# Eight-layer graph network with degree-weighted aggregation, layer norm and GELU

A Trainium2 kernel in raw Bass, and a series of changes to it. Each change is traced through the code, then its result is given.

The kernel runs eight graph layers over 10000 nodes and 10000 edges, with the edges laid out as 80 tiles of 127 and the node rows padded to 80 tiles of 128. A setup phase makes one-hot tables of the edge endpoints, counts degrees by matmul and runs six lookups of ten chunks each. In a lookup the tensor engine's `look_up` and `sum_up`, the scalar engine's `copy` and the vector engine's `mask` and `take` pass chunks on through `lk_ok`, `lk_ev`, `mk_ok`, `rd_ok` and `fl_ev`. Out-degrees go through `outs_c` to the DRAM table `outs_d`, from which the Pool engine gathers one row per edge into `dtab` once `outs_st` shows 16. After `setup_ok`, each layer gathers node rows, sums them with selection matmuls, multiplies by split weights and applies normalisation and GELU, with counted semaphores ordering the engines.

## The inputs

The reference program's inputs, by name, type and shape:

~~~text
x: float32 [10000, 512]
src: int32 [10000]
dst: int32 [10000]
L0_gnn_Ws: float32 [8, 512, 512]
L0_gnn_bs: float32 [8, 512]
L0_gnn_ln_g: float32 [8, 512]
L0_gnn_ln_b: float32 [8, 512]
~~~

## The kernel

This version passes the check below. Parts that the changes do not touch are left out, as marked.

~~~python
import concourse.bass as bass
from concourse import mybir
from contextlib import ExitStack
N = 10000
E = 10000
D = 512
LAYERS = 8
EPS = 1e-5
P = 128
KB = D // P
ET = P - 1
NE = 80
NR = 80
PADDED = NR * P
GS = 5
UN = 2 * GS
AHEAD = 3
FS = 8
COLS = 8
LEVELS = 3
SETS = LEVELS + 2
ITS_MIN, PAIRS_MIN = 3, 3
PRIME = 8
CT = 8
CE = CT * P
CH = NE // CT
HT = 16
G = 4
LOOKUPS = LEVELS + 3
FLY = 8
f32, f32r, i32, bf16 = mybir.dt.float32, mybir.dt.float32r, mybir.dt.int32, mybir.dt.bfloat16
ALU = mybir.AluOpType
ACT = mybir.ActivationFunctionType
def done(n):
    return n + PRIME
def straight(q):
    return q < CH or q % 3 == 2
def copied(q):
    return sum(not straight(i) for i in range(q))
def copy_no(a):
    return [q for q in range(LOOKUPS * CH) if not straight(q)][a]
def build(nc, x, src, dst, dst_prev, dst_row, Ws, bs, ln_g, ln_b, out):
    hbuf = nc.dram_tensor("h_rows", (PADDED, D), f32).ap()
    outs_d = nc.dram_tensor("out_degrees", (PADDED, COLS), f32).ap()
    ctx = ExitStack()
    with ctx:
        def sb(n, s, d=f32):
            return ctx.enter_context(nc.sbuf_tensor(n, s, d))
        def sem(n):
            return ctx.enter_context(nc.semaphore(n))
        agg_t = sb("agg_t", [P, KB, PADDED])
        w_hi = sb("w_hi", [P, KB, D], f32r)
        w_lo = sb("w_lo", [P, KB, D], f32r)
        w_raw = sb("w_raw", [P, 2, D])
        b_rows = sb("b_rows", [P, D], f32r)
        b_raw = w_raw
        with nc.sbuf_tensor("rows", [P, UN, D], f32) as gathered:
# ... lines 58 to 83 left out
        ps_g = ctx.enter_context(nc.psum_tensor("ps_a", [P, GS, KB, P], f32))
        ps_a = [ps_g[:, i, :, :] for i in range(GS)]
        ps_y = [ctx.enter_context(nc.psum_tensor(f"ps_y{i}", [P, D], f32)) for i in range(2)]
        ps_z = ctx.enter_context(nc.psum_tensor("ps_z", [P, D], f32))
# ... lines 88 to 93 left out
        def view(flat, shape, d):
            if d is not f32:
                flat = flat.bitcast(d)
            if len(shape) == 3:
                flat = flat.rearrange("p (a b) -> p a b", b=shape[2])
            if len(shape) == 4:
                flat = flat.rearrange("p (a b c) -> p a b c", b=shape[2], c=shape[3])
            if len(shape) == 5:
                flat = flat.rearrange("p (a b c d) -> p a b c d", b=shape[2], c=shape[3], d=shape[4])
            return flat
        def words(shape, d):
            size = 1
            for n in shape[1:]:
                size *= n
            return size * (2 if d is bf16 else 4) // 4
        def part(shape, d=f32):
            n = words(shape, d)
            flat = agg_t[:, :, :].rearrange("p k n -> p (k n)")[0:shape[0], Space.at:Space.at + n]
            Space.at += n
            return view(flat, shape, d)
        def lent(home, at, shape, d=f32):
            return view(home[0:shape[0], at:at + words(shape, d)], shape, d)
        w_raw_f = w_raw[:, :, :].rearrange("p a n -> p (a n)")
# ... lines 117 to 138 left out
        deg_h = part([NR, 2, P], bf16)
        flags_b = part([NR, P], bf16)
        only = part([NR, P])
        sets = part([NR, SETS, P])
        cls = part([NR, SETS, P])
        scans = part([NR, SETS, P])
        row_ends = part([NR, SETS])
        row_sums = part([NR, SETS])
        row_past = part([NR, SETS])
        before = part([NR, SETS])
        totals, reach = part([1, SETS]), part([1, SETS])
        rank_i = part([NR, P], i32)
        fidx = part([NR, P])
        rank_h = part([NR, 2, P], bf16)
        dtab = lent(rows_f, 1792, [P, NE, COLS])
        look = part([P, LOOKUPS, NE])
        flag_e = part([P, NE])
        flag_c = part([P, 2, CT], bf16)
        hot_c = part([P, 2, CT // G, NR, G], bf16)
        sets_of = part([P, NE])
        deg_e, root_e, wgt_e = part([P, NE]), part([P, NE]), part([P, NE])
        is_new = part([P, NE])
        keep = part([P, SETS, NE], bf16)
        col_sum, col_scan, pos = [part([P, SETS, NE]) for _ in range(3)]
        target, tile_f, lost = part([P, NE]), part([P, NE]), part([P, NE])
        spot_b = part([P, 2, NE], bf16)
        pieces = part([P, 7, NE], bf16)
        stage = part([P, 2, CE], bf16)
        masked = part([P, 2, CE], bf16)
        got_i = part([P, 4, NE], i32)
        got_w = part([P, 3, NE])
        new_i = part([P, NE], i32)
# ... lines 171 to 192 left out
        GX = 4
# ... lines 194 to 197 left out
        def final_rows(t, n):
            at = t // GX * D
            return agg_t[0:n, t % GX, at:at + D]
# ... lines 201 to 206 left out
        lk_ev = sem("lookup_rows_copied")
        mk_ok = sem("lookup_rows_masked")
        rd_ok = sem("lookup_rows_summed")
        fl_ev = sem("lookup_sums_kept")
        sc_in = sem("flagged_one_hots_made")
        sc_ok = sem("flagged_chunk_added")
        sums_ok = sem("row_sums_made")
        pre_ok = sem("prefix_done")
        fid_ok = sem("final_index_made")
        fidt_ok = sem("final_index_transposed")
        keep_ok = sem("edge_sets_marked")
        place_ok = sem("places_summed")
        outs_ok = sem("out_degrees_made")
        outs_st = sem("out_degrees_stored")
        dg_in = [sem(f"out_degrees_in{k}") for k in range(FLY)]
        deg_ok = sem("degree_products_made")
        root_ok = sem("degree_roots_made")
        put_in = sem("edge_values_made")
        put_ok = sem("edge_values_placed")
        news_ok = sem("new_marks_placed")
        rel_ok = sem("edge_places_summed")
        v_step = sem("vector_steps")
        p_step = sem("pool_setup_steps")
        rows_clear = sem("zero_row_made")
        h_clear = sem("h_cleared")
        prev_in = sem("dst_prev_in")
        tick = sem("pool_ticks")
        setup_ok = sem("setup_done")
# ... lines 235 to 277 left out
        def layer_counts(eng, L):
            own = slice(L, L + 1)
            pairs = eng.value_load(pairs_t[0:1, own], min_val=0, max_val=NR // 2 - PAIRS_MIN) + PAIRS_MIN
            its = eng.value_load(its_t[0:1, own], min_val=0, max_val=NE // UN - ITS_MIN) + ITS_MIN
            pb = eng.value_load(base_p[0:1, own], min_val=0, max_val=LAYERS * NR // 2)
            ib = eng.value_load(base_i[0:1, own], min_val=0, max_val=LAYERS * NE // UN)
            return pairs, its, pb, ib
        def all_tiles(eng):
            last = LAYERS - 1
            pairs = eng.value_load(pairs_t[0:1, last:last + 1], min_val=0, max_val=NR // 2 - PAIRS_MIN) + PAIRS_MIN
            pb = eng.value_load(base_p[0:1, last:last + 1], min_val=0, max_val=LAYERS * NR // 2)
            return pb * 2 + pairs * 2
        FULL = N // P
        TAIL = N - FULL * P
        QUADS = NR // GX
        TILES = [(t, P if t < FULL else TAIL) for t in range(FULL + 1)]
        @block.sync
        def _(sp):
            sp.dma_start(dst_i, dst).then_inc(h_st[1], 16)
            sp.dma_start(src_i, src).then_inc(h_st[0], 16)
            sp.dma_start(prev_i, dst_prev).then_inc(prev_in, 16)
            sp.wait_ge(rows_clear, 1)
            sp.dma_start(hbuf.rearrange("(a p) n -> p a n", p=P),
                         zero_row.unsqueeze(1).to_broadcast([P, NR, D])).then_inc(h_clear, 16)
            sp.wait_ge(h_clear, 16)
            sp.wait_ge(setup_ok, 1)
            counts = layer_counts(sp, 0)
            for L in range(LAYERS):
                pairs, its, pb, ib = counts
                base = pb * 2
                for q in range(KB):
                    sp.wait_ge(w_ok, done(L * KB + q - 1))
                    if q == 0:
                        sp.wait_ge(b_ok, done(L))
                    sp.dma_start(w_raw[:, q % 2, :], Ws[L, q * P:(q + 1) * P, :]).then_inc(raw_in[q % 2], 16)
# ... lines 313 to 331 left out
            def load(q):
                sp.dma_start(agg_t[:, :, bass.ds(q * D, D)],
                             x[bass.ds(q * D, D), :].rearrange("(k p) n -> p k n", p=P)).then_inc(x_in, 16)
            sp.wait_ge(lo_ok, done(base + late + 1))
            sp.sem_inc(sp_tick, 1)
# ... lines 337 to 345 left out
            for k in range(FULL % GX):
                sp.dma_start(agg_t[:, k, at:at + D], x[at + k * P:at + k * P + P, :]).then_inc(x_in, 16)
            sp.dma_start(final_rows(FULL, TAIL), x[FULL * P:N, :]).then_inc(x_in, 16)
            for t, n in TILES:
# ... lines 350 to 353 left out
        def _(pool):
# ... lines 355 to 357 left out
            g.iota(ramp, pattern=[[1, P], [0, G]], base=0, channel_multiplier=0,
                   allow_small_or_imprecise_dtypes=True).then_inc(p_step, 1)
            g.memset(zero_row, 0.0).then_inc(rows_clear, 1)
            g.memset(ident_f, 0.0).then_inc(p_step, 1)
# ... lines 362 to 364 left out
            g.iota(iota_i, pattern=[[1, P]], base=0, channel_multiplier=0).then_inc(p_step, 1)
            pool.wait_ge(p_step, 6)
            g.affine_select(out=ident_f, in_=ident_f, compare_op=ALU.not_equal, fill=1.0, base=0,
                            pattern=[[-1, P]], channel_multiplier=1).then_inc(p_step, 1)
# ... lines 369 to 371 left out
            g.memset(negm[:, :], -1.0).then_inc(p_step, 1)
            pool.wait_ge(p_step, 10)
            g.affine_select(out=negm[:, :], in_=negm[:, :], compare_op=ALU.not_equal, fill=0.0, base=0,
                            pattern=[[0, 1]], channel_multiplier=1).then_inc(p_step, 1)
            g.tensor_copy(ident_b, ident_f).then_inc(p_step, 1)
            g.tensor_copy(before_b, before_p).then_inc(p_step, 1)
            g.tensor_copy(ones_b, ones).then_inc(p_step, 1)
            g.tensor_tensor(upto_b, before_p, ident_f, ALU.add).then_inc(p_step, 1)
            pool.wait_ge(h_st[0], 16)
            pool.wait_ge(outs_st, 16)
            for t in range(NE):
                if t >= FLY:
                    pool.wait_ge(dg_in[t % FLY], 16 * (t // FLY))
                pool.wait_ge(mk_ok, t // 2 + 1)
                g.indirect_dma_start(out=dtab[:, t, :], out_offset=None, in_=outs_d[:, :],
                                     in_offset=bass.IndirectOffsetOnAxis(ap=src_i[:, t:t + 1], axis=0))\
                 .then_inc(dg_in[t % FLY], 16)
            pool.wait_ge(setup_ok, 1)
            def sum_stage(L, table, its, ib):
                with pool.Fori(0, its) as group:
                    i = ib * UN + group * UN
                    for k in range(UN):
                        if k % GS == 0:
                            pool.wait_ge(ix_ok, ib * 2 + group * 2 + (L * 2 + k // GS + 1))
                            pool.sem_inc(tick, 1)
                            pool.wait_ge(agg_ok, done(i + k - GS))
                            pool.sem_inc(tick, 1)
                        g.indirect_dma_start(out=rows[:, k, :], out_offset=None, in_=table[:, :],
                                             in_offset=bass.IndirectOffsetOnAxis(ap=slot[:, k:k + 1], axis=0))\
                         .then_inc(g_in[k], 16)
            def low(j, c, k):
                pool.wait_ge(hi_ok, done(j + 1))
                pool.sem_inc(tick, 1)
                g.tensor_tensor(s_lo[:, k, :, :], agg_t[:, :, bass.ds(c * P, P)], s_hi[:, k, :, :].bitcast(f32),
                                ALU.subtract).then_inc(lo_ok, 1)
            def inverse(j, k):
                pool.wait_ge(mv_ok, done(j + 1))
                pool.sem_inc(tick, 1)
                g.tensor_scalar(var[:, k:k + 1], mv[:, k, 1:2], EPS, None, ALU.add).then_inc(var_ok, 1)
                pool.wait_ge(var_ok, done(j + 1))
                g.tensor_tensor(rstd[:, k:k + 1], var[:, k:k + 1], mhalf[:, :], ALU.pow).then_inc(rs_ok, 1)
            def w_stage(pairs, pb):
                base, nb = pb * 2, pairs * 2
                low(base, 0, 0)
                low(base + 1, 1, 1)
                with pool.Fori(0, pairs - 1) as pair:
                    c = pair * 2
                    for k in range(2):
                        low(base + c + k + 2, c + k + 2, k)
                        inverse(base + c + k, k)
                inverse(base + nb - 2, 0)
                inverse(base + nb - 1, 1)
            def stored(n):
                for k in range(2):
                    pool.wait_ge(h_st[k], 16 + n * 8)
                    pool.sem_inc(tick, 1)
            counts = layer_counts(pool, 0)
# ... lines 429 to 438 left out
            def gather(t, n):
                if t >= FS:
                    pool.wait_ge(f_sum, t - FS + 1)
                g.indirect_dma_start(out=rows[0:n, t % FS, :], out_offset=None, in_=hbuf[:, :],
                                     in_offset=bass.IndirectOffsetOnAxis(ap=idx_f[0:n, t:t + 1], axis=0))\
                 .then_inc(hf_in[t % FS], 16)
            for t, n in TILES[0:FS]:
                gather(t, n)
            for q in range(QUADS):
                for t, n in TILES[q * GX + FS:q * GX + FS + GX]:
                    gather(t, n)
                own = slice(q % 2 * GX, q % 2 * GX + len(TILES[q * GX:q * GX + GX]))
                pool.wait_ge(f_ve, q + 1)
                g.tensor_tensor(f_rstd[:, own], f_var[:, own], mhalf[:, :].to_broadcast([P, own.stop - own.start]),
                                ALU.pow).then_inc(f_rs, 1)
        @block.vector
        def _(dve):
# ... lines 456 to 459 left out
            def link(ins):
                steps[0] += 1
                ins.then_inc(v_step, 1)
                dve.wait_ge(v_step, steps[0])
# ... lines 464 to 470 left out
            v.memset(row_past, 0.0).then_inc(v_step, 1)
            v.memset(outs_c, 0.0).then_inc(v_step, 1)
            steps[0] += 9
            dve.wait_ge(v_step, steps[0])
            for arrived, ends_i, n in ((h_st[1], dst_i, 2), (h_st[0], src_i, 0)):
# ... lines 476 to 478 left out
                link(v.tensor_copy(hilo[:, n:n + 2, :], hilo_i[:, n:n + 2, :]))
            def packed(values):
                return values.rearrange("p (a b) -> p a b", b=G)
            dve.wait_ge(p_step, 1)
# ... lines 483 to 492 left out
            v.memset(ones_r, 1.0).then_inc(v_step, 1)
            v.tensor_scalar(valid, node_i, float(N), None, ALU.is_lt).then_inc(v_step, 1)
            steps[0] += 3
            dve.wait_ge(prev_in, 16)
# ... lines 497 to 502 left out
            link(v.tensor_copy(deg_i, ins))
            link(v.tensor_scalar(rank_i, deg_i, P - 1, None, ALU.bitwise_and))
            link(v.tensor_copy(deg_h[:, 0, :], rank_i))
            link(v.tensor_scalar(deg_i, deg_i, 7, None, ALU.logical_shift_right))
            link(v.tensor_copy(deg_h[:, 1, :], deg_i))
            link(v.scalar_tensor_tensor(sets[:, SETS - 1, :], ins, 0.0, valid, ALU.is_gt, ALU.mult))
            dve.wait_ge(hist_ok, 2)
            link(v.tensor_copy(outs, ps_z[0:NR, 0:P]))
            link(v.scalar_tensor_tensor(only, outs, 0.0, valid, ALU.is_gt, ALU.mult))
            v.scalar_tensor_tensor(flags_b, only, float(P), deg_h[:, 0, :], ALU.mult, ALU.add).then_inc(val_ok, 1)
            v.tensor_copy(outs_c[:, :, 0], outs).then_inc(outs_ok, 1)
            link(v.tensor_tensor(sets[:, SETS - 2, :], only, sets[:, SETS - 1, :], ALU.mult))
            def mask(q):
                n, c = divmod(q, CH)
                low = dst_lo_t if n <= LEVELS else src_lo_t
                own = slice(c * CE, c * CE + CE)
                if straight(q):
                    dve.wait_ge(lk_ok, q + 1)
                    seen = ps_l[q % 2]
                else:
                    dve.wait_ge(lk_ev, copied(q) + 1)
                    seen = stage[:, copied(q) % 2, :]
                if q >= 2:
                    dve.wait_ge(rd_ok, q - 1)
                v.tensor_tensor(masked[:, q % 2, :], seen, low[:, own], ALU.mult).then_inc(mk_ok, 1)
            def take(q):
                n, c = divmod(q, CH)
                own = slice(c * CT, c * CT + CT)
                dve.wait_ge(rd_ok, q + 1)
                if n < LEVELS:
                    link(v.tensor_scalar(flag_c[:, q % 2, :], ps_r[q % 2][:, 0:CT], float(P), None, ALU.is_ge))
                v.tensor_copy(look[:, n, own], ps_r[q % 2][:, 0:CT]).then_inc(fl_ev, 1)
                if n < LEVELS:
                    if q >= 2:
                        dve.wait_ge(sc_ok, q - 1)
                    form = [P, CT // G, NR, G]
                    v.tensor_tensor(hot_c[:, q % 2, :, :, :], src_hi[:, c * CT // G:(c + 1) * CT // G, :, :],
                                    packed(flag_c[:, q % 2, :]).unsqueeze(2).to_broadcast(form), ALU.mult)\
                     .then_inc(sc_in, 1)
            def lookup(n):
                for q in range(n * CH, n * CH + CH):
                    mask(q)
                    if q > n * CH:
                        take(q - 1)
                take(n * CH + CH - 1)
            dve.wait_ge(turned, 2 * CH)
            for lev in range(LEVELS):
                lookup(lev)
                dve.wait_ge(sc_ok, lev * CH + CH)
                link(v.scalar_tensor_tensor(only, ps_y[1][0:NR, 0:P], 0.0, valid, ALU.is_gt, ALU.mult))
                if lev == 0:
                    v.scalar_tensor_tensor(flags_b, only, float(P), deg_h[:, 1, :], ALU.mult, ALU.add)\
                     .then_inc(val_ok, 1)
                else:
                    v.tensor_scalar(flags_b, only, float(P), None, ALU.mult).then_inc(val_ok, 1)
                link(v.tensor_tensor(sets[:, SETS - 3 - lev, :], only, sets[:, SETS - 1, :], ALU.mult))
            flat = "p a b -> p (a b)"
# ... lines 560 to 566 left out
            dve.wait_ge(pre_ok, 2)
            link(v.tensor_tensor(before, ps_y[1][0:NR, 0:SETS], row_past, ALU.subtract))
            link(v.tensor_copy(totals, ps_y[1][0:1, 8:8 + SETS]))
            link(v.tensor_tensor(scans, scans, before.unsqueeze(2).to_broadcast([NR, SETS, P]), ALU.add))
            link(v.tensor_tensor(scans, scans, cls, ALU.mult))
            link(v.tensor_reduce(fidx, scans.rearrange("p a b -> p b a"), mybir.AxisListType.X, ALU.add))
            v.engine_nop().then_inc(fid_ok, 1)
            link(v.tensor_copy(rank_i, fidx))
            link(v.tensor_scalar(deg_i, rank_i, 7, None, ALU.logical_shift_right))
            link(v.tensor_scalar(rank_i, rank_i, P - 1, None, ALU.bitwise_and))
            v.tensor_copy(rank_h[:, 0, :], deg_i).then_inc(val_ok, 1)
            v.tensor_copy(rank_h[:, 1, :], rank_i).then_inc(val_ok, 1)
            link(v.tensor_tensor_scan(reach, ones_r[0:1, 0:SETS], totals, 0.0, ALU.mult, ALU.add))
            dve.wait_ge(fidt_ok, 1)
            link(v.tensor_copy(idx_f[:, :], ps_y[1][:, P:P + NR]))
            lookup(LEVELS)
            for n in range(LEVELS + 1):
                link(v.scalar_tensor_tensor(sets_of, look[:, n, :], float(P), sets_of, ALU.is_ge, ALU.add))
            for n in range(SETS):
                link(v.tensor_scalar(keep[:, n, :], sets_of, float(SETS - n), None, ALU.is_equal))
            v.engine_nop().then_inc(keep_ok, 1)
            for n in range(2):
                link(v.tensor_scalar(flag_e, look[:, n, :], float(P), float(-P), ALU.is_ge, ALU.mult))
                link(v.tensor_tensor(look[:, n, :], look[:, n, :], flag_e, ALU.add))
            link(v.scalar_tensor_tensor(deg_e, look[:, 1, :], float(P), look[:, 0, :], ALU.mult, ALU.add))
            dve.wait_ge(place_ok, 2)
            cols = SETS * NE
# ... lines 594 to 632 left out
            for k in range(FLY):
                dve.wait_ge(dg_in[k], 16 * (NE // FLY))
            link(v.tensor_tensor(deg_e, deg_e, dtab[:, :, 0], ALU.mult))
            v.tensor_scalar(deg_e, deg_e, 1.0, None, ALU.max).then_inc(deg_ok, 1)
            dve.wait_ge(root_ok, 1)
            link(v.reciprocal(root_e, root_e))
            link(v.tensor_tensor(wgt_e, deg_e, root_e, ALU.mult))
            link(v.tensor_tensor(wgt_e, wgt_e, root_e, ALU.mult))
            link(v.tensor_scalar(wgt_e, wgt_e, -0.5, 1.5, ALU.mult, ALU.add))
            link(v.tensor_tensor(wgt_e, wgt_e, root_e, ALU.mult))
            for n in range(3):
                link(v.tensor_copy(pieces[:, 4 + n, :], wgt_e))
                if n < 2:
                    link(v.tensor_tensor(wgt_e, wgt_e, pieces[:, 4 + n, :], ALU.subtract))
            lookup(LEVELS + 1)
            lookup(LEVELS + 2)
            for n in range(2):
                link(v.tensor_copy(pieces[:, 2 + n, :], look[:, LEVELS + 1 + n, :]))
            for c in range(CH):
                k = c % 2
                if c >= 2:
                    dve.wait_ge(put_ok, c - 1)
                own = slice(c * CT, c * CT + CT)
                packs = slice(k * CT // G, (k + 1) * CT // G)
                for hot, n, digits in ((put_lo, 1, P), (put_hi, 0, NR)):
                    form = [P, CT // G, digits, G]
                    v.tensor_tensor(hot[:, packs, :, :], ramp[:, 0:digits, :].unsqueeze(1).to_broadcast(form),
                                    packed(spot_b[:, n, own]).unsqueeze(2).to_broadcast(form), ALU.is_equal)\
                     .then_inc(v_step, 1)
                steps[0] += 2
                dve.wait_ge(v_step, steps[0])
                for h in range(CT // G):
                    form = [P, 7, NR, G]
                    mine = slice(c * CT + h * G, c * CT + h * G + G)
                    v.tensor_tensor(put_v[:, packs.start + h, :, :, :],
                                    put_hi[:, packs.start + h, :, :].unsqueeze(1).to_broadcast(form),
                                    pieces[:, :, mine].unsqueeze(2).to_broadcast(form), ALU.mult)\
                     .then_inc(put_in, 1)
            dve.wait_ge(put_ok, CH)
            link(v.tensor_copy(got_i.rearrange(flat), ps_f[0][:, 0:4 * NE]))
            link(v.tensor_scalar(new_i, got_i[:, 1, :], 1, None, ALU.bitwise_and))
            v.tensor_copy(new_b, new_i).then_inc(news_ok, 1)
            link(v.tensor_copy(got_w.rearrange(flat), ps_f[1][:, 0:3 * NE]))
            link(v.tensor_scalar(got_i[:, 1, :], got_i[:, 1, :], 1, None, ALU.logical_shift_right))
# ... lines 677 to 688 left out
            def select(i, k):
                v.tensor_scalar(sel[:, k % GS, :], iota[:, :], rel[:, bass.ds(i, 1)], wgt[:, bass.ds(i, 1)],
                                ALU.is_equal, ALU.mult).then_inc(sel_ok, 1)
            def indices(L, t, half):
                table = idx_h if L > 0 else idx_now
                v.tensor_copy(slot[:, half * GS:half * GS + GS], table[:, bass.ds(t, GS)]).then_inc(ix_ok, 1)
            def first_tiles(L):
                for half in range(2):
                    indices(L, half * GS, half)
                for k in range(AHEAD):
                    select(k, k)
            def zero_tail(nb):
                v.tensor_copy(agg_t[:, :, bass.ds((nb - 2) * P, 2 * P)],
                              zcol[:, :].unsqueeze(2).to_broadcast([P, KB, 2 * P])).then_inc(v_tail, 1)
            def sum_stage(L, its, pb, ib, nb):
                base = pb * 2
                dve.wait_ge(lo_ok, done(base))
                dve.sem_inc(dve_tick, 1)
                zero_tail(nb)
                v.memset(agg_t[:, :, 0:1], 0.0).then_inc(zero_ok, 1)
                def tiles(first, end):
                    with dve.Fori(first, end) as group:
                        t = group * UN
                        i = ib * UN + t
                        for k in range(UN):
                            r0 = dve.value_load(q0[0:1, bass.ds(t + k, 1)], min_val=0, max_val=N + 1)
                            dve.wait_ge(agg_ok, done(i + k + 1))
                            select(t + k + AHEAD, k + AHEAD)
                            dve.wait_ge(edge_ok, done(i + k))
                            dve.sem_inc(dve_tick, 1)
                            dve.wait_ge(ev_ok, done(i + k + 1))
                            col = agg_t[:, :, bass.ds(r0, 1)]
                            v.tensor_tensor(col, ps_a[k % GS][:, :, 0:1], col, ALU.add).then_inc(edge_ok, 1)
                            if k % GS == GS - 1:
                                indices(L, t + k // GS * GS + UN, k // GS)
                for q in range(KB):
                    if q % 2 == 0:
                        tiles(q // 2, q // 2 + 1)
                    if q == 0:
                        dve.wait_ge(y_ok, done(base))
                        dve.sem_inc(dve_tick, 1)
                    dve.wait_ge(raw_in[q % 2], (L * 2 + q // 2 + 1) * 16)
                    dve.sem_inc(dve_tick, 1)
                    v.tensor_copy(w_hi[:, q, :], w_raw[:, q % 2, :]).then_inc(wh_ok, 1)
                    dve.wait_ge(wh_ok, L * KB + q + 1)
                    v.tensor_tensor(w_lo[:, q, :], w_raw[:, q % 2, :], w_hi[:, q, :].bitcast(f32), ALU.subtract)\
                     .then_inc(w_ok, 1)
                dve.wait_ge(b_in, (L + 1) * 16)
                dve.sem_inc(dve_tick, 1)
                v.tensor_copy(b_rows[0:2, :], b_raw[0:2, 0, :]).then_inc(bh_ok, 1)
                dve.wait_ge(bh_ok, L + 1)
                v.scalar_tensor_tensor(b_rows[0:2, :], b_rows[0:2, :].bitcast(f32), negm[:, :], b_raw[0:2, 0, :],
                                       ALU.mult, ALU.add).then_inc(b_ok, 1)
                tiles(2, its)
                if L + 1 < LAYERS:
                    dve.wait_ge(ix_ok, ib * 2 + its * 2 + (L * 2 + 2))
                    dve.wait_ge(sel_ok, ib * UN + its * UN + (L + 1) * AHEAD)
                    dve.sem_inc(dve_tick, 1)
                    first_tiles(L + 1)
# ... lines 748 to 758 left out
            def scale(j, k):
                dve.wait_ge(t_ok, done(j + 1))
                dve.sem_inc(dve_tick, 1)
                dve.wait_ge(rs_ok, done(j + 1))
                v.scalar_tensor_tensor(ps_t[k], ps_t[k], rstd[:, k:k + 1], bet,
                                       ALU.mult, ALU.add).then_inc(u_ok, 1)
# ... lines 765 to 786 left out
            def add(t, n):
                dve.wait_ge(hf_in[t % FS], 16 * (t // FS + 1))
                own = final_rows(t, n)
                v.tensor_tensor(own, own, rows[0:n, t % FS, :], ALU.add).then_inc(f_sum, 1)
            def spread(t, n):
                dve.wait_ge(f_sum, t + 1)
                v.bn_stats(f_stats[0:n, t % FS, :], final_rows(t, n)).then_inc(f_st, 1)
            def mean(t, n):
                dve.wait_ge(f_st, t + 1)
                v.bn_aggr(f_mean[0:n, t % FS, :], f_stats[0:n, t % FS, :]).then_inc(f_mv, 1)
            def shift(q):
                own = slice(q % 2 * GX, q % 2 * GX + len(TILES[q * GX:q * GX + GX]))
                dve.wait_ge(f_rs, q + 1)
                v.scalar_tensor_tensor(f_shift[:, own], f_mean[:, own, 0], -1.0, f_rstd[:, own],
                                       ALU.mult, ALU.mult).then_inc(f_sh, 1)
# ... lines 802 to 812 left out
            shift(QUADS - 2)
            shift(QUADS - 1)
        @block.scalar
        def _(act):
            a = nc.scalar
            for s in (ev_ok, hi_ok, h_ok):
                act.sem_inc(s, PRIME)
            for n in range(2 * CH):
                u, table = n // 2, (dst_hi_t, dst_lo_t)[n % 2]
                rows_n = (NR, P)[n % 2]
                act.wait_ge(turn_ok, n + 1)
                a.activation(table[:, u * CE:u * CE + CE], ps_l[n % 2][0:rows_n, :], ACT.Copy).then_inc(turned, 1)
            act.wait_ge(outs_ok, 1)
            act.dma_start(outs_d.rearrange("(a b) c -> a b c", b=P), outs_c).then_inc(outs_st, 16)
            def copy(q):
                c = copied(q)
                act.wait_ge(lk_ok, q + 1)
                if c >= 2:
                    act.wait_ge(mk_ok, copy_no(c - 2) + 1)
                a.activation(stage[:, c % 2, :], ps_l[q % 2], ACT.Copy).then_inc(lk_ev, 1)
            def turn(m):
                table = (src_hi_t, src_lo_t)[m % 2]
                rows_n = (NR, P)[m % 2]
                act.wait_ge(sturn_ok, m + 1)
                a.activation(table[:, m // 2 * D:m // 2 * D + D], ps_z[0:rows_n, :], ACT.Copy).then_inc(sturned, 1)
            for q in range((LEVELS + 1) * CH):
                if not straight(q):
                    copy(q)
                turn(q)
            act.wait_ge(deg_ok, 1)
            a.activation(root_e, deg_e, ACT.Sqrt).then_inc(root_ok, 1)
            for q in range((LEVELS + 1) * CH, LOOKUPS * CH):
                if not straight(q):
                    copy(q)
            act.preload_act_table(ACT.Gelu)
            def hold(s, n):
                act.wait_ge(s, n)
                act.sem_inc(act_tick, 1)
            act.wait_ge(setup_ok, 1)
            def sum_stage(L, its, pb, ib):
                hold(lo_ok, done(pb * 2))
                act.wait_ge(v_tail, L + 1)
                act.wait_ge(zero_ok, L + 1)
                with act.Fori(0, its) as group:
                    t = group * UN
                    for k in range(UN):
                        i = ib * UN + t
                        r0 = act.value_load(q0[0:1, bass.ds(t + k, 1)], min_val=0, max_val=N + 1)
                        hold(agg_ok, done(i + k + 1))
                        hold(ev_ok, done(i + k))
                        a.activation(agg_t[:, :, bass.ds(r0 + 1, P - 1)], ps_a[k % GS][:, :, 1:P], ACT.Copy)\
                         .then_inc(ev_ok, 1)
            def high(j, c, k):
                hold(y_ok, done(j - 1))
                a.activation(s_hi[:, k, :, :], agg_t[:, :, bass.ds(c * P, P)], ACT.Copy).then_inc(hi_ok, 1)
            def gelu(j, j_pair, k, last, at):
                hold(u_ok, done(j + 1))
                hold(h_st[k], j_pair * 8 + 16)
                a.activation(made[k], ps_t[k], ACT.Gelu).then_inc(h_ok, 1)
                if last:
                    hold(h_ok, done(j + 1))
                    act.dma_start(hbuf[at, :], made[k]).then_inc(h_st[k], 16)
            def w_stage(L, pairs, its, pb, ib):
                base, nb = pb * 2, pairs * 2
# ... lines 877 to 898 left out
            def add_eps(q):
                last = min(q * GX + GX, len(TILES))
                own = slice(q % 2 * GX, q % 2 * GX + last - q * GX)
                act.wait_ge(f_mv, last)
                a.activation(f_var[:, own], f_mean[:, own, 1], ACT.Copy, bias=EPS).then_inc(f_ve, 1)
            def result(q):
                act.wait_ge(f_sh, q + 1)
                for t, n in TILES[q * GX:q * GX + GX]:
                    k, own = t % FS, final_rows(t, n)
                    a.activation(own, own, ACT.Identity, bias=f_shift[0:n, k:k + 1], scale=f_rstd[0:n, k:k + 1])\
                     .then_inc(f_o, 1)
# ... lines 910 to 915 left out
        def _(pe):
            mm = nc.tensor.matmul
            for s in (agg_ok, y_ok):
                pe.sem_inc(s, PRIME)
            def count(c, high, low, acc, ready):
                pe.wait_ge(hot_ok, ready + 2 * c + 2)
                for t in range(c * HT, c * HT + HT):
                    m = mm(acc[0:NR, 0:P], high[:, t // G, :, t % G], low[:, t // G, :, t % G], start=t == 0, stop=t == NE - 1)
                if c == NE // HT - 1:
                    m.then_inc(hist_ok, 1)
            def turn_dst(u):
                for k, (hot, rows_n) in enumerate(((dst_hi, NR), (dst_lo, P))):
                    if u > 0:
                        pe.wait_ge(turned, 2 * u + k - 1)
                    for j in range(CT):
                        m = mm(ps_l[k][0:rows_n, j * P:j * P + P], hot[:, (u * CT + j) // G, :, j % G], ident_b,
                               start=True, stop=True)
                    m.then_inc(turn_ok, 1)
            def turn_src(m_no):
                hot, rows_n = ((src_hi, NR), (src_lo, P))[m_no % 2]
                if m_no > 0:
                    pe.wait_ge(sturned, m_no)
                for j in range(KB):
                    m = mm(ps_z[0:rows_n, j * P:j * P + P], hot[:, m_no // 2, :, j], ident_b,
                           start=True, stop=True)
                m.then_inc(sturn_ok, 1)
            pe.wait_ge(p_step, 15)
            for c in range(NE // HT):
                count(c, dst_hi, dst_lo, ps_y[1], 0)
                turn_dst(c)
            for c in range(NE // HT):
                count(c, src_hi, src_lo, ps_z, 2 * (NE // HT))
                turn_dst(NE // HT + c)
            def look_up(q):
                n, c = divmod(q, CH)
                values = flags_b if n <= LEVELS else rank_h[:, n - LEVELS - 1, :]
                high = dst_hi_t if n <= LEVELS else src_hi_t
                if q < 2:
                    pe.wait_ge(turned, 2 * CH)
                elif straight(q - 2):
                    pe.wait_ge(mk_ok, q - 1)
                else:
                    pe.wait_ge(lk_ev, copied(q - 2) + 1)
                if c == 0:
                    pe.wait_ge(val_ok, n + 1)
                if q == (LEVELS + 1) * CH:
                    pe.wait_ge(sturned, (LEVELS + 1) * CH)
                for h in range(2):
                    m = mm(ps_l[q % 2][:, h * D:h * D + D], values,
                           high[:, c * CE + h * D:c * CE + h * D + D], start=True, stop=True)
                m.then_inc(lk_ok, 1)
            def sum_up(q):
                pe.wait_ge(mk_ok, q + 1)
                if q >= 2:
                    pe.wait_ge(fl_ev, q - 1)
                for j in range(CT):
                    m = mm(ps_r[q % 2][:, j:j + 1], masked[:, q % 2, j * P:j * P + P], ones_b[:, 0:1],
                           start=True, stop=True)
                m.then_inc(rd_ok, 1)
            def add_up(q):
                pe.wait_ge(sc_in, q + 1)
                for j in range(CT):
                    t = q % CH * CT + j
                    m = mm(ps_y[1][0:NR, 0:P], hot_c[:, q % 2, j // G, :, j % G], src_lo[:, t // G, :, t % G],
                           start=t == 0, stop=t == NE - 1)
                m.then_inc(sc_ok, 1)
            def lookup(n, between=None):
                first = n * CH
                look_up(first)
                look_up(first + 1)
                if between is not None:
                    between()
                for q in range(first, first + CH):
                    sum_up(q)
                    if q + 2 < first + CH:
                        look_up(q + 2)
                    if n <= LEVELS:
                        turn_src(q)
                    if n < LEVELS and q > first:
                        add_up(q - 1)
                if n < LEVELS:
                    add_up(first + CH - 1)
            def ranks():
                pe.wait_ge(sums_ok, 1)
                mm(ps_y[1][0:NR, 0:SETS], before_p[0:NR, 0:NR], row_sums, start=True, stop=False)
                mm(ps_y[1][0:NR, 0:SETS], ones[0:NR, 0:NR], row_past, start=False, stop=True).then_inc(pre_ok, 1)
                mm(ps_y[1][0:1, 8:8 + SETS], ones[0:NR, 0:1], row_sums, start=True, stop=True).then_inc(pre_ok, 1)
                pe.wait_ge(fid_ok, 1)
                nc.tensor.transpose(ps_y[1][:, P:P + NR], fidx, ident_f[0:NR, 0:NR]).then_inc(fidt_ok, 1)
            def places():
                pe.wait_ge(keep_ok, 1)
                marks = keep.rearrange("p a b -> p (a b)")
                mm(ps_y[1][:, 0:SETS * NE], before_b, marks, start=True, stop=True).then_inc(place_ok, 1)
                mm(ps_z[:, 0:SETS * NE], ones_b, marks, start=True, stop=True).then_inc(place_ok, 1)
            for lev in range(LEVELS):
                lookup(lev)
            lookup(LEVELS, ranks)
            lookup(LEVELS + 1, places)
            lookup(LEVELS + 2)
            for c in range(CH):
                k = c % 2
                for j in range(CT):
                    t, pack = c * CT + j, (k * CT + j) // G
                    if j % G == 0:
                        pe.wait_ge(put_in, t // G + 1)
                    mm(ps_f[0][:, 0:4 * NE].rearrange("p (a b) -> p a b", b=NE), put_lo[:, pack, :, j % G],
                       put_v[:, pack, 0:4, :, j % G], start=t == 0, stop=t == NE - 1)
                    m = mm(ps_f[1][:, 0:3 * NE].rearrange("p (a b) -> p a b", b=NE), put_lo[:, pack, :, j % G],
                           put_v[:, pack, 4:7, :, j % G], start=t == 0, stop=t == NE - 1)
                m.then_inc(put_ok, 1)
            pe.wait_ge(news_ok, 1)
            mm(ps_f[2][:, 0:NE], upto_b, new_b, start=True, stop=True)
            mm(ps_f[3][0:1, 0:NE], ones_b[:, 0:1], new_b, start=True, stop=True).then_inc(rel_ok, 1)
            pe.wait_ge(setup_ok, 1)
            def sum_stage(L, its, ib):
                with pe.Fori(0, its) as group:
                    for k in range(UN):
                        i = ib * UN + group * UN
                        pe.wait_ge(sel_ok, i + (L * AHEAD + k + 1))
                        pe.sem_inc(pe_tick, 1)
                        pe.wait_ge(g_in[k], (ib + group + 1) * 16)
                        pe.sem_inc(pe_tick, 1)
                        for b in range(KB):
                            m = mm(ps_a[k % GS][:, b, :], rows[:, k, b * P:(b + 1) * P], sel[:, k % GS, :],
                                   start=True, stop=True)
                        m.then_inc(agg_ok, 1)
# ... lines 1042 to 1071 left out
def kernel(x, src, dst, L0_gnn_Ws, L0_gnn_bs, L0_gnn_ln_g, L0_gnn_ln_b):
# ... lines 1073 to 1075 left out
    def tiles(e):
        flat = np.full(NE * ET, N, e.dtype)
        flat[:E] = e
        laid = np.full((P, NE), N, e.dtype)
        laid[:ET] = flat.reshape(NE, ET).T
        return laid
# ... lines 1082 to 1087 left out
    args = [nc.dram_tensor(k, v.shape, mybir.dt.from_np(v.dtype), kind="ExternalInput").ap()
            for k, v in arrays.items()]
    args.append(nc.dram_tensor("out_0", (N, D), f32, kind="ExternalOutput").ap())
# ... lines 1091 to 1093 left out
~~~

## The check

Each version is built for the chip and then run in the instruction-level simulator with its race detector on. The run must end, and the outputs must be finite and agree with the reference within bounds. A version can fail by a data race (a PSUM bank conflict among them), a semaphore race, a deadlock, NaN or inf, wrong values, a read of memory that it has not written, or a refusal by the build. The simulator fills memory that was never written with NaN and refuses most reads of bytes that still belong to an earlier tile.

## Change 1, to the kernel above

~~~diff
--- before.py
+++ after.py
@@ -296,7 +296,12 @@
             sp.dma_start(dst_i, dst).then_inc(h_st[1], 16)
             sp.dma_start(src_i, src).then_inc(h_st[0], 16)
             sp.dma_start(prev_i, dst_prev).then_inc(prev_in, 16)
+            sp.wait_ge(outs_ok, 1)
+            sp.dma_start(outs_d.rearrange("(a b) c -> a b c", b=P), outs_c).then_inc(outs_st, 16)
+            sp.wait_ge(outs_st, 16)
             sp.wait_ge(rows_clear, 1)
+            for k in range(FLY):
+                sp.wait_ge(dg_in[k], 16 * (NE // FLY))
             sp.dma_start(hbuf.rearrange("(a p) n -> p a n", p=P),
                          zero_row.unsqueeze(1).to_broadcast([P, NR, D])).then_inc(h_clear, 16)
             sp.wait_ge(h_clear, 16)
@@ -835,10 +840,13 @@
                 rows_n = (NR, P)[m % 2]
                 act.wait_ge(sturn_ok, m + 1)
                 a.activation(table[:, m // 2 * D:m // 2 * D + D], ps_z[0:rows_n, :], ACT.Copy).then_inc(sturned, 1)
-            for q in range((LEVELS + 1) * CH):
-                if not straight(q):
-                    copy(q)
-                turn(q)
+            for lev in range(LEVELS + 1):
+                first, end = lev * CH, lev * CH + CH
+                for q in range(first, end):
+                    for m in range(first if q == first else q + 2, min(q + 3, end)):
+                        if not straight(m):
+                            copy(m)
+                    turn(q)
             act.wait_ge(deg_ok, 1)
             a.activation(root_e, deg_e, ACT.Sqrt).then_inc(root_ok, 1)
             for q in range((LEVELS + 1) * CH, LOOKUPS * CH):
~~~

The change adds to the sync engine a store of `outs_c` to `outs_d` and waits on `dg_in` before the `hbuf` clear, and lets the scalar engine's `copy` calls run ahead of `turn`. Two things are to be checked: whether every write of `outs_d` has landed before the gathers into `dtab` read it, and whether the new `copy`/`turn` order agrees with the order of `look_up` and `turn_src`.

The scalar engine still runs `act.dma_start(outs_d.rearrange("(a b) c -> a b c", b=P), outs_c).then_inc(outs_st, 16)`, and the sync engine now issues the same transfer of the same 80 x 128 x 8 words. Each is preceded by a wait for `outs_ok` at 1, which one vector instruction raises. The scalar engine has no wait on `outs_st`. The stores sit on two queues, and the Trainium skill's page "DMA: Bandwidth & Descriptors" gives only a waited completion semaphore as an order between DMAs. The two writes of `outs_d` are unordered.

The shared count is a second fault. Together the stores add 32, so `pool.wait_ge(outs_st, 16)` can pass with eight engines done with both stores and eight with neither, and a chip could gather unwritten rows. It is met later: it takes increments of both stores, and those of the second land only after that store's issue, where the two writes already meet.

The tensor engine issues `look_up(q + 2)` before `turn_src(q)`, matching `copy(q + 2)` before `turn(q)`. That order holds; the two stores race.

Verdict: it fails with a data race.

Result: the version failed with a data race.

~~~text
RaceCondition: Single-core race (core 0)
WRITE(out_degrees) without proper synchronization with prior op WRITE(out_degrees) that updates out_degrees_stored to 16, but this WRITE only waited on out_degrees_stored >= 0. Both are SDMA packets (numbered per (queue, engine) ring, over the whole run, in the order their producers registered them): prior is packets on HWDGE queue of SP (qSPDynamicHW) engines 0,1,2,3,4,5,6,7,8,9,10,11,12,13,14,15 (#3 on engine 0); current is packets on HWDGE queue of Activation (qActDynamicHW) engines 0,1,2,3,4,5,6,7,8,9,10,11,12,13,14,15 (#0 on engine 0): different DMA queues, and nothing but a waited semaph [cut]
[cut]
~~~

## Change 2, to the kernel above

~~~diff
--- before.py
+++ after.py
@@ -26,7 +26,8 @@
 CH = NE // CT
 HT = 16
 G = 4
-LOOKUPS = LEVELS + 3
+LOOKUPS = LEVELS + 2
+HALF = CH // 2
 FLY = 8
 f32, f32r, i32, bf16 = mybir.dt.float32, mybir.dt.float32r, mybir.dt.int32, mybir.dt.bfloat16
 ALU = mybir.AluOpType
@@ -42,6 +43,7 @@
 def build(nc, x, src, dst, dst_prev, dst_row, Ws, bs, ln_g, ln_b, out):
     hbuf = nc.dram_tensor("h_rows", (PADDED, D), f32).ap()
     outs_d = nc.dram_tensor("out_degrees", (PADDED, COLS), f32).ap()
+    ranks_d = nc.dram_tensor("node_ranks", (PADDED, COLS), f32).ap()
     ctx = ExitStack()
     with ctx:
         def sb(n, s, d=f32):
@@ -151,6 +153,7 @@
         fidx = part([NR, P])
         rank_h = part([NR, 2, P], bf16)
         dtab = lent(rows_f, 1792, [P, NE, COLS])
+        rtab = lent(rows_f, 1792 + NE * COLS, [P, NE // 2, COLS])
         look = part([P, LOOKUPS, NE])
         flag_e = part([P, NE])
         flag_c = part([P, 2, CT], bf16)
@@ -219,6 +222,8 @@
         outs_ok = sem("out_degrees_made")
         outs_st = sem("out_degrees_stored")
         dg_in = [sem(f"out_degrees_in{k}") for k in range(FLY)]
+        rk_ok = sem("ranks_laid_out")
+        rk_st = sem("ranks_stored")
         deg_ok = sem("degree_products_made")
         root_ok = sem("degree_roots_made")
         put_in = sem("edge_values_made")
@@ -382,9 +387,17 @@
             for t in range(NE):
                 if t >= FLY:
                     pool.wait_ge(dg_in[t % FLY], 16 * (t // FLY))
-                pool.wait_ge(mk_ok, t // 2 + 1)
+                pool.wait_ge(mk_ok, t // 3 + 1)
                 g.indirect_dma_start(out=dtab[:, t, :], out_offset=None, in_=outs_d[:, :],
                                      in_offset=bass.IndirectOffsetOnAxis(ap=src_i[:, t:t + 1], axis=0))\
+                 .then_inc(dg_in[t % FLY], 16)
+            pool.wait_ge(rk_st, 16)
+            for u in range(NE // 2):
+                t = NE + u
+                pool.wait_ge(dg_in[t % FLY], 16 * (t // FLY))
+                pool.wait_ge(mk_ok, LEVELS * CH + u // 2 + 1)
+                g.indirect_dma_start(out=rtab[:, u, :], out_offset=None, in_=ranks_d[:, :],
+                                     in_offset=bass.IndirectOffsetOnAxis(ap=src_i[:, NE // 2 + u:NE // 2 + u + 1], axis=0))\
                  .then_inc(dg_in[t % FLY], 16)
             pool.wait_ge(setup_ok, 1)
             def sum_stage(L, table, its, ib):
@@ -515,7 +528,8 @@
             def mask(q):
                 n, c = divmod(q, CH)
                 low = dst_lo_t if n <= LEVELS else src_lo_t
-                own = slice(c * CE, c * CE + CE)
+                at = (c if n <= LEVELS else c % HALF) * CE
+                own = slice(at, at + CE)
                 if straight(q):
                     dve.wait_ge(lk_ok, q + 1)
                     seen = ps_l[q % 2]
@@ -576,6 +590,7 @@
             link(v.tensor_scalar(rank_i, rank_i, P - 1, None, ALU.bitwise_and))
             v.tensor_copy(rank_h[:, 0, :], deg_i).then_inc(val_ok, 1)
             v.tensor_copy(rank_h[:, 1, :], rank_i).then_inc(val_ok, 1)
+            v.tensor_copy(outs_c[:, :, 0], fidx).then_inc(rk_ok, 1)
             link(v.tensor_tensor_scan(reach, ones_r[0:1, 0:SETS], totals, 0.0, ALU.mult, ALU.add))
             dve.wait_ge(fidt_ok, 1)
             link(v.tensor_copy(idx_f[:, :], ps_y[1][:, P:P + NR]))
@@ -645,9 +660,15 @@
                 if n < 2:
                     link(v.tensor_tensor(wgt_e, wgt_e, pieces[:, 4 + n, :], ALU.subtract))
             lookup(LEVELS + 1)
-            lookup(LEVELS + 2)
             for n in range(2):
-                link(v.tensor_copy(pieces[:, 2 + n, :], look[:, LEVELS + 1 + n, :]))
+                link(v.tensor_copy(pieces[:, 2 + n, 0:NE // 2],
+                                   look[:, LEVELS + 1, n * NE // 2:(n + 1) * NE // 2]))
+            for k in range(FLY):
+                dve.wait_ge(dg_in[k], 16 * ((NE + NE // 2) // FLY))
+            link(v.tensor_copy(new_i[:, 0:NE // 2], rtab[:, :, 0]))
+            link(v.tensor_scalar(got_i[:, 0, 0:NE // 2], new_i[:, 0:NE // 2], 7, None, ALU.logical_shift_right))
+            link(v.tensor_scalar(got_i[:, 1, 0:NE // 2], new_i[:, 0:NE // 2], P - 1, None, ALU.bitwise_and))
+            link(v.tensor_copy(pieces[:, 2:4, NE // 2:NE], got_i[:, 0:2, 0:NE // 2]))
             for c in range(CH):
                 k = c % 2
                 if c >= 2:
@@ -836,6 +857,9 @@
                 act.wait_ge(sturn_ok, m + 1)
                 a.activation(table[:, m // 2 * D:m // 2 * D + D], ps_z[0:rows_n, :], ACT.Copy).then_inc(sturned, 1)
             for q in range((LEVELS + 1) * CH):
+                if q == LEVELS * CH:
+                    act.wait_ge(rk_ok, 1)
+                    act.dma_start(ranks_d.rearrange("(a b) c -> a b c", b=P), outs_c).then_inc(rk_st, 16)
                 if not straight(q):
                     copy(q)
                 turn(q)
@@ -948,8 +972,9 @@
                 turn_dst(NE // HT + c)
             def look_up(q):
                 n, c = divmod(q, CH)
-                values = flags_b if n <= LEVELS else rank_h[:, n - LEVELS - 1, :]
+                values = flags_b if n <= LEVELS else rank_h[:, c // HALF, :]
                 high = dst_hi_t if n <= LEVELS else src_hi_t
+                at = (c if n <= LEVELS else c % HALF) * CE
                 if q < 2:
                     pe.wait_ge(turned, 2 * CH)
                 elif straight(q - 2):
@@ -958,11 +983,13 @@
                     pe.wait_ge(lk_ev, copied(q - 2) + 1)
                 if c == 0:
                     pe.wait_ge(val_ok, n + 1)
+                if n > LEVELS and c == HALF:
+                    pe.wait_ge(val_ok, n + 2)
                 if q == (LEVELS + 1) * CH:
                     pe.wait_ge(sturned, (LEVELS + 1) * CH)
                 for h in range(2):
                     m = mm(ps_l[q % 2][:, h * D:h * D + D], values,
-                           high[:, c * CE + h * D:c * CE + h * D + D], start=True, stop=True)
+                           high[:, at + h * D:at + h * D + D], start=True, stop=True)
                 m.then_inc(lk_ok, 1)
             def sum_up(q):
                 pe.wait_ge(mk_ok, q + 1)
@@ -1011,7 +1038,6 @@
                 lookup(lev)
             lookup(LEVELS, ranks)
             lookup(LEVELS + 1, places)
-            lookup(LEVELS + 2)
             for c in range(CH):
                 k = c % 2
                 for j in range(CT):
~~~

The change replaces half of the two rank lookups with gathers from a new table `ranks_d`, stored from `outs_c`, and folds the remaining halves into one lookup. Two things are to be checked: whether the store to `outs_d` has finished reading `outs_c` before `fidx` is copied into it, and whether each half-lookup pairs the right part of `rank_h` with the right columns of `src_hi_t` and `src_lo_t`.

The scalar engine's store into `outs_d` reads all of `outs_c`, and ahead of the copy of `fidx` its reading is known to be over only when `outs_st` shows 16. Among the printed lines only `pool.wait_ge(outs_st, 16)` waits for that count. The vector engine comes to `v.tensor_copy(outs_c[:, :, 0], fidx).then_inc(rk_ok, 1)` through waits on `turned`, `lk_ok`, `lk_ev`, `rd_ok`, `sc_ok`, `pre_ok` and its own `v_step`. An `lk_ev` count shows that the scalar engine has issued the store, since the copies follow it in that queue, but not that the transfer has ended. `dg_in`, which does follow the Pool wait, is waited for only further down, before the product into `deg_e`.

In the rank lookup `c // HALF` picks digit 0 for chunks 0 to 4 and digit 1 for 5 to 9, and `c % HALF` gives columns 0 to 5119 to both `look_up` and `mask`. That pairing holds.

The copy of `fidx` writes every eighth word of `outs_c` with nothing ordering it behind the store's read. That is a data race, and a chip could store ranks as degrees.

Verdict: it fails with a data race.

Result: the version failed with a data race.

~~~text
RaceCondition: Single-core race (core 0)
WRITE(rows) without proper synchronization with prior op READ(rows) that updates out_degrees_stored to 16, but this WRITE only waited on out_degrees_stored >= 0. The prior op is SDMA packets on HWDGE queue of Activation (qActDynamicHW) engines 0,1,2,3,4,5,6,7,8,9,10,11,12,13,14,15 (#0 on engine 0).
Prior Instruction I-13190 : ACT DMACopy wait:S[out_degrees_made]>=1 out=[dt.float32@out_degrees_set:[[1024, 80], [1, 1024]]] in=[dt.float32@rows_set+768:[[5120, 80], [1, 1024]]] queue=qActDynamicHW mode=Copy oob_is_err=True cce_op=AluOpType.bypass single_packet=False ant_dge_precooked=True  update:S[out_degrees_stored]+=16
Current Instruction I-4033 : DVE TensorCopy out=[dt.float32@rows_set+768:[[5120, 80], [8, 128]]] in=[dt.float32@agg_t_set+5038:[[40960, 80], [1, 128]]]  update:S[ranks_laid_out]++1
~~~

## Change 3, to the kernel above

~~~diff
--- before.py
+++ after.py
@@ -26,7 +26,8 @@
 CH = NE // CT
 HT = 16
 G = 4
-LOOKUPS = LEVELS + 3
+LOOKUPS = LEVELS + 2
+HALF = CH // 2
 FLY = 8
 f32, f32r, i32, bf16 = mybir.dt.float32, mybir.dt.float32r, mybir.dt.int32, mybir.dt.bfloat16
 ALU = mybir.AluOpType
@@ -42,6 +43,7 @@
 def build(nc, x, src, dst, dst_prev, dst_row, Ws, bs, ln_g, ln_b, out):
     hbuf = nc.dram_tensor("h_rows", (PADDED, D), f32).ap()
     outs_d = nc.dram_tensor("out_degrees", (PADDED, COLS), f32).ap()
+    ranks_d = nc.dram_tensor("node_ranks", (PADDED, COLS), f32).ap()
     ctx = ExitStack()
     with ctx:
         def sb(n, s, d=f32):
@@ -151,6 +153,7 @@
         fidx = part([NR, P])
         rank_h = part([NR, 2, P], bf16)
         dtab = lent(rows_f, 1792, [P, NE, COLS])
+        rtab = lent(rows_f, 1792 + NE * COLS, [P, NE // 2, COLS])
         look = part([P, LOOKUPS, NE])
         flag_e = part([P, NE])
         flag_c = part([P, 2, CT], bf16)
@@ -219,6 +222,8 @@
         outs_ok = sem("out_degrees_made")
         outs_st = sem("out_degrees_stored")
         dg_in = [sem(f"out_degrees_in{k}") for k in range(FLY)]
+        rk_ok = sem("ranks_laid_out")
+        rk_st = sem("ranks_stored")
         deg_ok = sem("degree_products_made")
         root_ok = sem("degree_roots_made")
         put_in = sem("edge_values_made")
@@ -382,9 +387,17 @@
             for t in range(NE):
                 if t >= FLY:
                     pool.wait_ge(dg_in[t % FLY], 16 * (t // FLY))
-                pool.wait_ge(mk_ok, t // 2 + 1)
+                pool.wait_ge(mk_ok, t // 3 + 1)
                 g.indirect_dma_start(out=dtab[:, t, :], out_offset=None, in_=outs_d[:, :],
                                      in_offset=bass.IndirectOffsetOnAxis(ap=src_i[:, t:t + 1], axis=0))\
+                 .then_inc(dg_in[t % FLY], 16)
+            pool.wait_ge(rk_st, 16)
+            for u in range(NE // 2):
+                t = NE + u
+                pool.wait_ge(dg_in[t % FLY], 16 * (t // FLY))
+                pool.wait_ge(mk_ok, LEVELS * CH + u // 2 + 1)
+                g.indirect_dma_start(out=rtab[:, u, :], out_offset=None, in_=ranks_d[:, :],
+                                     in_offset=bass.IndirectOffsetOnAxis(ap=src_i[:, NE // 2 + u:NE // 2 + u + 1], axis=0))\
                  .then_inc(dg_in[t % FLY], 16)
             pool.wait_ge(setup_ok, 1)
             def sum_stage(L, table, its, ib):
@@ -515,7 +528,8 @@
             def mask(q):
                 n, c = divmod(q, CH)
                 low = dst_lo_t if n <= LEVELS else src_lo_t
-                own = slice(c * CE, c * CE + CE)
+                at = (c if n <= LEVELS else c % HALF) * CE
+                own = slice(at, at + CE)
                 if straight(q):
                     dve.wait_ge(lk_ok, q + 1)
                     seen = ps_l[q % 2]
@@ -576,6 +590,8 @@
             link(v.tensor_scalar(rank_i, rank_i, P - 1, None, ALU.bitwise_and))
             v.tensor_copy(rank_h[:, 0, :], deg_i).then_inc(val_ok, 1)
             v.tensor_copy(rank_h[:, 1, :], rank_i).then_inc(val_ok, 1)
+            dve.wait_ge(outs_st, 16)
+            v.tensor_copy(outs_c[:, :, 0], fidx).then_inc(rk_ok, 1)
             link(v.tensor_tensor_scan(reach, ones_r[0:1, 0:SETS], totals, 0.0, ALU.mult, ALU.add))
             dve.wait_ge(fidt_ok, 1)
             link(v.tensor_copy(idx_f[:, :], ps_y[1][:, P:P + NR]))
@@ -645,9 +661,15 @@
                 if n < 2:
                     link(v.tensor_tensor(wgt_e, wgt_e, pieces[:, 4 + n, :], ALU.subtract))
             lookup(LEVELS + 1)
-            lookup(LEVELS + 2)
             for n in range(2):
-                link(v.tensor_copy(pieces[:, 2 + n, :], look[:, LEVELS + 1 + n, :]))
+                link(v.tensor_copy(pieces[:, 2 + n, 0:NE // 2],
+                                   look[:, LEVELS + 1, n * NE // 2:(n + 1) * NE // 2]))
+            for k in range(FLY):
+                dve.wait_ge(dg_in[k], 16 * ((NE + NE // 2) // FLY))
+            link(v.tensor_copy(new_i[:, 0:NE // 2], rtab[:, :, 0]))
+            link(v.tensor_scalar(got_i[:, 0, 0:NE // 2], new_i[:, 0:NE // 2], 7, None, ALU.logical_shift_right))
+            link(v.tensor_scalar(got_i[:, 1, 0:NE // 2], new_i[:, 0:NE // 2], P - 1, None, ALU.bitwise_and))
+            link(v.tensor_copy(pieces[:, 2:4, NE // 2:NE], got_i[:, 0:2, 0:NE // 2]))
             for c in range(CH):
                 k = c % 2
                 if c >= 2:
@@ -836,6 +858,9 @@
                 act.wait_ge(sturn_ok, m + 1)
                 a.activation(table[:, m // 2 * D:m // 2 * D + D], ps_z[0:rows_n, :], ACT.Copy).then_inc(sturned, 1)
             for q in range((LEVELS + 1) * CH):
+                if q == LEVELS * CH:
+                    act.wait_ge(rk_ok, 1)
+                    act.dma_start(ranks_d.rearrange("(a b) c -> a b c", b=P), outs_c).then_inc(rk_st, 16)
                 if not straight(q):
                     copy(q)
                 turn(q)
@@ -948,8 +973,9 @@
                 turn_dst(NE // HT + c)
             def look_up(q):
                 n, c = divmod(q, CH)
-                values = flags_b if n <= LEVELS else rank_h[:, n - LEVELS - 1, :]
+                values = flags_b if n <= LEVELS else rank_h[:, c // HALF, :]
                 high = dst_hi_t if n <= LEVELS else src_hi_t
+                at = (c if n <= LEVELS else c % HALF) * CE
                 if q < 2:
                     pe.wait_ge(turned, 2 * CH)
                 elif straight(q - 2):
@@ -958,11 +984,13 @@
                     pe.wait_ge(lk_ev, copied(q - 2) + 1)
                 if c == 0:
                     pe.wait_ge(val_ok, n + 1)
+                if n > LEVELS and c == HALF:
+                    pe.wait_ge(val_ok, n + 2)
                 if q == (LEVELS + 1) * CH:
                     pe.wait_ge(sturned, (LEVELS + 1) * CH)
                 for h in range(2):
                     m = mm(ps_l[q % 2][:, h * D:h * D + D], values,
-                           high[:, c * CE + h * D:c * CE + h * D + D], start=True, stop=True)
+                           high[:, at + h * D:at + h * D + D], start=True, stop=True)
                 m.then_inc(lk_ok, 1)
             def sum_up(q):
                 pe.wait_ge(mk_ok, q + 1)
@@ -1011,7 +1039,6 @@
                 lookup(lev)
             lookup(LEVELS, ranks)
             lookup(LEVELS + 1, places)
-            lookup(LEVELS + 2)
             for c in range(CH):
                 k = c % 2
                 for j in range(CT):
~~~

The change folds two rank lookups into one over half the edges, gathers the other half's ranks from `ranks_d` into `rtab`, and waits on `outs_st` before reusing `outs_c`. Two things are to be checked: whether `outs_c` is free of readers when `fidx` is copied into it, and whether `pieces[:, 2:4, :]` receives both rank digits for every edge column.

`outs_c` is read by the scalar engine's store into `outs_d`, the only line that adds to `outs_st`, by 16. The vector engine runs `dve.wait_ge(outs_st, 16)` before `v.tensor_copy(outs_c[:, :, 0], fidx).then_inc(rk_ok, 1)`. The Pool gathers read `outs_d`, not `outs_c`. The second store waits for `rk_ok` at 1, so it reads the finished ranks. No reader is left when `fidx` arrives.

For edge columns 0 to 39, chunks 0 to 4 look up `rank_h[:, 0, :]` and chunks 5 to 9 `rank_h[:, 1, :]`, both over columns `c % HALF` in `look_up` and `mask`. They fill `look[:, LEVELS + 1, 0:40]` and `40:80`, which go to planes 2 and 3 of `pieces`.

For columns 40 to 79, `rtab` is split by a shift of 7 and a mask of 127, the same digits in the same order. Each `dg_in` gets ten and then five gathers, 240, which equals `16 * ((NE + NE // 2) // FLY)`. The last gather needs `mk_ok` at 30 + 19 + 1 = 50, and the five lookups make 50 masks before the vector engine's wait for 240.

Verdict: it passes the check.

Result: the version passed the check.

## Change 4, on top of change 3

~~~diff
--- before.py
+++ after.py
@@ -984,8 +984,6 @@
                     pe.wait_ge(lk_ev, copied(q - 2) + 1)
                 if c == 0:
                     pe.wait_ge(val_ok, n + 1)
-                if n > LEVELS and c == HALF:
-                    pe.wait_ge(val_ok, n + 2)
                 if q == (LEVELS + 1) * CH:
                     pe.wait_ge(sturned, (LEVELS + 1) * CH)
                 for h in range(2):
~~~

The change removes from `look_up` the wait on `val_ok` that preceded chunk `HALF` of the rank lookup. Two things are to be checked: whether the remaining waits on `mk_ok` and `lk_ev` order the write of `rank_h[:, 1, :]` before the matmuls that read it, and whether the `val_ok` wait at `c == 0` covers the write of `rank_h[:, 0, :]`.

`rank_h[:, 1, :]` is written by a vector copy that stands before `lookup(LEVELS)` in that engine's stream. Chunk `HALF` is q = 45, and its matmuls read it. `look_up(45)` still waits for `lk_ev` at `copied(43) + 1`, which is 23. Moreover, ahead of `look_up(40)` the tensor engine has run `sum_up(39)`, which waits for `mk_ok` at 40.

Mask 39 follows the `rank_h` copy by the `fidx` copy, a linked scan, the wait on `fidt_ok` and nine other masks. The linked scan's `v_step` wait covers that copy. The fortieth `mk_ok` increment, made by a later vector instruction behind that wait, therefore comes after `rank_h[:, 1, :]` is in place, so chunks 45 to 49 read a finished digit.

`val_ok` is raised once for the first `flags_b`, three times in the level loop, and then by the two `rank_h` copies in order. At q = 40, `pe.wait_ge(val_ok, n + 1)` asks for 5, exactly the copy into `rank_h[:, 0, :]`. Both digits stay ordered before their matmuls.

Verdict: it passes the check.

Result: the version passed the check.

## Change 5, to the kernel above

~~~diff
--- before.py
+++ after.py
@@ -296,7 +296,12 @@
             sp.dma_start(dst_i, dst).then_inc(h_st[1], 16)
             sp.dma_start(src_i, src).then_inc(h_st[0], 16)
             sp.dma_start(prev_i, dst_prev).then_inc(prev_in, 16)
+            sp.wait_ge(outs_ok, 1)
+            sp.dma_start(outs_d.rearrange("(a b) c -> a b c", b=P), outs_c).then_inc(outs_st, 16)
+            sp.wait_ge(outs_st, 16)
             sp.wait_ge(rows_clear, 1)
+            for k in range(FLY):
+                sp.wait_ge(dg_in[k], 16 * (NE // FLY))
             sp.dma_start(hbuf.rearrange("(a p) n -> p a n", p=P),
                          zero_row.unsqueeze(1).to_broadcast([P, NR, D])).then_inc(h_clear, 16)
             sp.wait_ge(h_clear, 16)
@@ -822,8 +827,6 @@
                 rows_n = (NR, P)[n % 2]
                 act.wait_ge(turn_ok, n + 1)
                 a.activation(table[:, u * CE:u * CE + CE], ps_l[n % 2][0:rows_n, :], ACT.Copy).then_inc(turned, 1)
-            act.wait_ge(outs_ok, 1)
-            act.dma_start(outs_d.rearrange("(a b) c -> a b c", b=P), outs_c).then_inc(outs_st, 16)
             def copy(q):
                 c = copied(q)
                 act.wait_ge(lk_ok, q + 1)
~~~

The change moves the store of `outs_c` to `outs_d` from the scalar engine to the sync engine, which then also waits for all `dg_in` gathers before clearing `hbuf`. Two things are to be checked: whether the gathers into `dtab` can finish without any later sync-engine work, and whether `outs_st` reaches 16 only after `outs_d` is fully written.

A gather into `dtab` stands behind `h_st[0]` at 16, `outs_st` at 16, the earlier gathers on its slot and `mk_ok` at `t // 2 + 1`, at most 40. The index load and the store that feed the first two are issued by the sync engine ahead of its new `dg_in` waits, and the store needs only `outs_ok`. The fortieth mask is the last of `lookup(LEVELS)`, which precedes the vector engine's own `dg_in` waits and uses only loads already issued. Eighty gathers over eight semaphores make ten each, so 160 is reached with no later sync work, and the clear follows.

After the move, one line adds to `outs_st`. Its 80 x 128 x 8 transfer covers all 10240 rows. The 80 outer rows divide over 16 engines, and the Trainium skill's page "DMA: Bandwidth & Descriptors" states that only the full 16 means all data landed.

The source is complete too: the memset of `outs_c` is covered by a `v_step` wait, and `outs_ok` comes with the copy of `outs`. The gathers read a finished table.

Verdict: it passes the check.

Result: the version passed the check.

## Change 6, on top of change 3

~~~diff
--- before.py
+++ after.py
@@ -990,7 +990,7 @@
                     pe.wait_ge(sturned, (LEVELS + 1) * CH)
                 for h in range(2):
                     m = mm(ps_l[q % 2][:, h * D:h * D + D], values,
-                           high[:, at + h * D:at + h * D + D], start=True, stop=True)
+                           high[:, c * CE + h * D:c * CE + h * D + D], start=True, stop=True)
                 m.then_inc(lk_ok, 1)
             def sum_up(q):
                 pe.wait_ge(mk_ok, q + 1)
@@ -1039,6 +1039,7 @@
                 lookup(lev)
             lookup(LEVELS, ranks)
             lookup(LEVELS + 1, places)
+            lookup(LEVELS + 2)
             for c in range(CH):
                 k = c % 2
                 for j in range(CT):
~~~

The change makes `look_up` index `high` by `c * CE` instead of `at`, and adds a `lookup(LEVELS + 2)` call on the tensor engine. Two things are to be checked: whether `look_up` and `mask` use the same edge columns of `src_hi_t` and `src_lo_t` in each chunk, and whether every wait inside the added `lookup` is met by an increment on another engine.

For lookups up to `LEVELS`, `at` equals `c * CE`, so nothing moves there. In the rank lookup, chunks 5 to 9 now take `src_hi_t` columns from 5120 up, while `mask` still takes `src_lo_t` at `c % HALF`, columns 0 to 5119. High and low one-hots of different edges are multiplied, which gives wrong second digits. That fault would show only in the outputs, which need the run to end.

The vector engine runs lookups 0 to 4 and raises `mk_ok` 50 times, and with `LOOKUPS` at 5 the scalar engine copies up to q = 49. The added call starts at q = 50. `look_up(50)` finds `lk_ev` at 26 and `val_ok` at 6, and `look_up(51)` finds `lk_ev` at 27, all met. Then `sum_up(50)` waits for `mk_ok` at 51.

No mask is left to raise it. The tensor engine stands before its placing matmuls, so `put_ok` stays at 0. The vector engine makes chunks 0 and 1 and, at c = 2, waits for `put_ok` at 1. The tensor engine waits for a mask that never comes, and the vector engine waits on the tensor engine's later work: a deadlock.

Verdict: it deadlocks.

Result: the version deadlocked.

~~~text
DeadlockException: Deadlock detected!
simulate(): machine quiescent with 17 timeline(s) still parked — deadlock:
  core 0 I-13358: parked on SemWait { wait: SyncWait { sync_type: semaphore, id: 142, ant_name: Some("setup_done"), wait_mode: sem_ge_imm, wait_value: Some(1), wait_reg: None }, receive_overhead_ns: 4 }
  core 0 I-1684: parked on SemWait { wait: SyncWait { sync_type: semaphore, id: 142, ant_name: Some("setup_done"), wait_mode: sem_ge_imm, wait_value: Some(1), wait_reg: None }, receive_overhead_ns: 8 }
  core 0 I-18890: parked on SemWait { wait: SyncWait { sync_type: semaphore, id: 107, ant_name: Some("lookup_rows_masked"), wait_mode: sem_ge_imm, wait_value: Some(51), wait_reg: None }, receive_overhead_ns: 12 }
[cut]
~~~
